# Two transformer layers, softmax then linear attention, each with a SwiGLU block

A Trainium2 kernel in raw Bass, and a series of changes to it. Each change is traced through the code, then its result is given.

The kernel runs two transformer layers on 4 sequences of 1024 tokens, with hand-placed semaphores ordering every engine. In layer 0 the tensor engine's `main(i)` interleaves, per pair of units and over 32 groups, the score products that feed the row maxima (`a_step`, PSUM banks 0 to 3), the scores for the exponential (`b_pair`, banks 4 and 5, and late in the last pair also 0 and 1) and the products with V (`pv`, banks 6 and 7). The vector engine takes the maxima and splits each into three parts, the scalar engine takes the exponentials, and the sync queue moves the stacked operands and the context through DRAM and copies the split maxima into `qb`. A startup loop runs the first 44 score steps together with the SwiGLU pieces after the first 20, and the last pair already projects the first sequence's context with `project_ctx(0, n)`. Counts such as `a_scores`, `max_taken`, `nm_step`, `exp_done`, `pv_done` and `cn_loaded` order each buffer's writers and readers.

## The inputs

The reference program's inputs, by name, type and shape:

~~~text
L0_attn_hidden_states: float32 [4, 1024, 128]
L0_attn_Wq: float32 [128, 128]
L0_attn_bq: float32 [128]
L0_attn_Wk: float32 [8, 128]
L0_attn_Wv: float32 [8, 128]
L0_attn_bv: float32 [8]
L0_attn_Wo: float32 [128, 128]
L0_attn_bo: float32 [128]
L0_ffn_w_gate: int32 [384, 128]
L0_ffn_w_up: int32 [384, 128]
L0_ffn_w_down: int32 [128, 384]
L1_attn_Wq: float32 [128, 128]
L1_attn_bq: float32 [128]
L1_attn_Wk: float32 [128, 128]
L1_attn_bk: float32 [128]
L1_attn_Wv: float32 [128, 128]
L1_attn_bv: float32 [128]
L1_attn_Wo: float32 [128, 128]
L1_attn_bo: float32 [128]
L1_attn_beta: float32 [1]
L1_ffn_w_gate: int32 [384, 128]
L1_ffn_w_up: int32 [384, 128]
L1_ffn_w_down: int32 [128, 384]
~~~

## The kernel

This version passes the check below. Parts that the changes do not touch are left out, as marked.

~~~python
import numpy as np
import concourse.bass as bass
from concourse import mybir
from contextlib import ExitStack
F32 = mybir.dt.float32
BF16 = mybir.dt.bfloat16
I32 = mybir.dt.int32
ACT = mybir.ActivationFunctionType
ALU = mybir.AluOpType
AX = mybir.AxisListType
ds = bass.ds
B, T, D = 4, 1024, 128
P = 128
H0, HD = 16, 8
HID, BLK = 384, 3
NT = B * T // P
TPC = 4
CH = TPC * P
NC = B * T // CH
EPS = 1e-5
W_SCALE = float(np.float32(1.0 / 127.0))
Q_SCALE = HD ** -0.5
HG = 2
HPG = H0 // HG
PAIRS = B * HG
UNITS = 2 * PAIRS
KT = T // P
GROUPS = KT * 2
A_STEPS = TPC * HPG
AHEAD = 12
ROWS = 9 * HD
MROWS = 3
ARENA = 44 * CH
W_Q0, W_O0, W_Q1, W_K1, W_V1, W_O1, W_KV0 = range(7)
W_GATE, W_UP, W_DOWN = (7, 16), (10, 19), (13, 22)
NW = 25
def build(nc, x_in, Wq0, bq0, Wk0, Wv0, bv0, Wo0, bo0, wg0, wu0, wd0,
          Wq1, bq1, Wk1, bk1, Wv1, bv1, Wo1, bo1, beta1, wg1, wu1, wd1, out):
    ctx = ExitStack()
    with ctx:
        def sb(name, shape, dt=F32):
            return ctx.enter_context(nc.sbuf_tensor(name, shape, dt))
        def sem(name):
            return ctx.enter_context(nc.semaphore(name))
        q_scr = nc.dram_tensor("q_scr", [3 * HD, PAIRS, HPG, T], BF16, kind="Internal").ap()
        k_scr = nc.dram_tensor("k_scr", [3, B, HG, 32, T], BF16, kind="Internal").ap()
        c_scr = nc.dram_tensor("c_scr", [PAIRS, 2, P, CH], F32, kind="Internal").ap()
        r_scr = nc.dram_tensor("r_scr", [PAIRS, 2, 4, 2, CH], F32, kind="Internal").ap()
        n_scr = nc.dram_tensor("n_scr", [PAIRS, P // HG, T], F32, kind="Internal").ap()
        k_rd = k_scr.rearrange("n b g r t -> n (b g) r t")
        c_rd = c_scr.rearrange("i u (g r) t -> i u g r t", r=32)
        xres = sb("xres", [P, NT, D])
        xnT = sb("xnT", [P, B * T])
        wT = sb("wT", [P, NW, D])
        ident = sb("ident", [P, P])
        ones = sb("ones", [P, CH])
        ones_row = sb("ones_row", [MROWS, T], BF16)
        bo_b = sb("bo_b", [P, 2, D])
        cols = sb("cols", [P, 24])
        bq0c, kvbc, bq1c, bk1c, bv1c = (cols[:, n:n + 1] for n in range(5))
        bq1s, bk1s, be = (cols[:, n:n + 1] for n in range(5, 8))
        q_bias, k_bias = cols[:, 8:9], cols[:, 9:10]
        nq_bias, nk_bias, nbe = (cols[:, n:n + 1] for n in range(10, 13))
        dq_b, dk_b = cols[:, 13:14], cols[:, 14:15]
        stats = sb("stats", [P, NT, 6])
        mv = sb("mv", [P, NT, 2])
        rstd = sb("rstd", [P, NT])
        vare = sb("vare", [P, NT])
        tmp32 = sb("tmp32", [P, NT])
        probs = sb("probs", [P, 2, 4, CH])
# ... lines 71 to 85 left out
        def carve(buffer, at):
            at = [at]
            def part(words):
                at[0] += words
                assert at[0] <= buffer.shape[-1], (at, buffer.shape)
                return buffer[:, at[0] - words:at[0]]
            return part
        part = carve(arena, 0)
        v_all = part(PAIRS * KT * 64).rearrange("p (i k s c) -> p i k s c", i=PAIRS, k=KT, s=2)
        qf = part(NC * CH).rearrange("p (c t) -> p c t", c=NC)
        nat_words = part(NW * D)
# ... lines 97 to 110 left out
        def two(n=1):
            return part(2 * n * CH).rearrange("p (s n t) -> p s n t", s=2, n=n)[:, :, 0 if n == 1 else slice(0, n), :]
# ... lines 113 to 121 left out
        ps = ctx.enter_context(nc.psum_tensor("ps", [P, 8, CH], F32))
# ... lines 123 to 200 left out
        def wait(eng, s, count):
            if not isinstance(count, int) or count > 0:
                eng.wait_ge(s, count)
        def address(eng, *aps):
            for ap in aps:
                if not isinstance(ap.offset, int):
                    eng.compute_val(ap.offset * mybir.dt.size(ap.dtype))
        def pairs(eng, body, first, last):
            for i in range(first):
                body(i)
            with eng.Fori(first, PAIRS - last) as i:
                body(i)
            for i in range(PAIRS - last, PAIRS):
                body(i)
        def batches(eng, body):
            body(0)
            with eng.Fori(1, B - 1) as b:
                body(b)
            body(B - 1)
        def is_first(b):
            return isinstance(b, int) and b == 0
        def is_last(b):
            return isinstance(b, int) and b == B - 1
        def is_last_pair(i):
            return isinstance(i, int) and i == PAIRS - 1
        def b_bank(i, g, k):
            if is_last_pair(i) and (g > A_OVER or g == A_OVER and k >= 2):
                return (4, 5, 0, 1)[k]
            return 4 + k % 2
        @block.sync
        def _(sp):
# ... lines 232 to 239 left out
            def store_q(c):
                b, tc = divmod(c, 2)
                sp.wait_ge(q_step, 4 * c + 4)
                for p in range(3):
                    dst = bass.AP(tensor=q_scr.tensor,
                                  offset=(p * HD * PAIRS + b * HG) * HPG * T + tc * CH,
                                  ap=[[T, H0], [PAIRS * HPG * T, HD], [1, CH]])
                    sp.dma_start(dst, q_parts[:, tc, p, :]).then_inc(q_stored[tc], 16)
            store_q(0)
# ... lines 249 to 252 left out
            def stacks(q_dst, k_dst, i, par):
                q_src = q_scr[:, ds(i, 1), :, par * CH:(par + 1) * CH].squeeze(1)
                moves = [(q_dst[24 * n:24 * n + 24, par, :, :], q_src) for n in range(3)]
                for n in range(3):
                    src = k_rd[n, ds(i, 1), 0:HD, :].squeeze(0).unsqueeze(0).broadcast_to([3, HD, T])
                    moves.append((k_dst[24 * n:24 * n + 24, par, :], src))
                address(sp, *(src for _, src in moves))
                return moves
            def load_a(i, par):
                u = 2 * i + par
                moves = stacks(qa, ka, i, par)
                wait(sp, a_scores, A_STEPS * (u - 1))
                for dst, src in moves:
                    sp.dma_start(dst, src).then_inc(a_in[par], 16)
            def load_b(i, par):
                u = 2 * i + par
                moves = stacks(qb, kb, i, par)
                moves.append((v_st[:, par, :, :, :].rearrange("p k s c -> p (k s c)"),
                              v_all[:, ds(i, 1), :, :, :].rearrange("p i k s c -> p (i k s c)")))
                wait(sp, pv_done, GROUPS * (u - 1))
                for dst, src in moves:
                    sp.dma_start(dst, src).then_inc(b_in[par], 16)
            def load_m(i, par):
                u = 2 * i + par
                sp.wait_ge(nm_step, 4 * u + 4)
                for p in range(MROWS):
                    sp.dma_start(qb[ROWS + p:ROWS + p + 1, par, :, :],
                                 nm_parts[:, par, p, :]).then_inc(m_in[par], 16)
            def store_ctx(i, par):
                dst = c_scr[ds(i, 1), par, :, :].squeeze(0)
                address(sp, dst)
                sp.wait_ge(ctx_taken, 2 * i + par + 1)
                sp.dma_start(dst, ctx_raw[:, par, :]).then_inc(ctx_stored[par], 16)
            def load_sums(p):
                src = c_scr[ds(p, 1), :, :, :]
                src = bass.AP(tensor=c_scr.tensor, offset=src.offset + 16 * CH,
                              ap=[[32 * CH, 8], [64, 16], [1, 64]])
                address(sp, src)
                for n in range(2):
                    sp.wait_ge(ctx_stored[n], 16 * (p + 1))
                sp.dma_start(sums[:, :], src).then_inc(sums_in, 16)
            def store_rsum(p):
                dst = r_scr[ds(p, 1)].squeeze(0).rearrange("u g s (a t) -> (u g s a) t", t=64)
                address(sp, dst)
                sp.wait_ge(rsum_ready, p + 1)
                sp.dma_start(dst, rsum[:, :]).then_inc(rsum_stored, 16)
            def load_ctx(p):
                moves = []
                for par in range(2):
                    for s in range(2):
                        rows = slice(32 * s, 32 * s + 32)
                        moves.append((ctx_in[rows, par, :], c_rd[ds(p, 1), par, :, 8 * s:8 * s + 8, :].squeeze(0)))
                        moves.append((rec_in[rows, par, :], r_scr[ds(p, 1), par, :, s, :].squeeze(0).unsqueeze(1)
                                      .broadcast_to([4, HD, CH])))
                address(sp, *(src for _, src in moves))
                sp.wait_ge(rsum_stored, 16 * (p + 1))
                for dst, src in moves:
                    sp.dma_start(dst, src).then_inc(ctx_loaded, 16)
            def store_ctx_n(p):
                dst = n_scr[ds(p, 1)].squeeze(0)
                address(sp, dst)
                sp.wait_ge(ctx_n_ready, p + 1)
                sp.dma_start(dst, ctx_n.rearrange("p u t -> p (u t)")).then_inc(ctx_n_stored, 16)
            sp.wait_ge(kb_ones, 32)
            load_a(0, 0)
            load_a(0, 1)
            sp.wait_ge(v_ones, 3)
            sp.wait_ge(v_all_ready, 8)
            load_b(0, 0)
            for c in range(2, NC):
                store_q(c)
            load_m(0, 0)
            for tc in range(2):
                sp.wait_ge(q_stored[tc], 48 * B)
            load_a(1, 0)
            def load_cn(b):
                src = n_scr[ds(2 * b, 2)].rearrange("i r t -> (i r) t")
                if b == 0:
                    sp.wait_ge(a_scores, A_STEPS * UNITS)
                sp.wait_ge(ctx_n_stored, 16 * min(2 * b + 2, PAIRS))
                wait(sp, proj_done, 2 * b)
                sp.dma_start(cn, src).then_inc(cn_loaded, 16)
            def during(i):
                last = isinstance(i, int) and i + 1 >= PAIRS
                last2 = isinstance(i, int) and i + 2 >= PAIRS
                if not is_first(i):
                    store_ctx(i - 1, 1)
                load_b(i, 1)
                if not is_first(i):
                    load_sums(i - 1)
                if not last:
                    load_a(i + 1, 1)
                if not is_first(i):
                    store_rsum(i - 1)
                if last:
                    load_cn(0)
                load_m(i, 1)
                if not is_first(i):
                    load_ctx(i - 1)
                store_ctx(i, 0)
                if not last:
                    load_b(i + 1, 0)
                if not last2:
                    load_a(i + 2, 0)
                if not is_first(i):
                    store_ctx_n(i - 1)
                if not last:
                    load_m(i + 1, 0)
            pairs(sp, during, 1, 2)
            def store(b, tc):
                dst = out[ds(b, 1), tc * CH:(tc + 1) * CH, :].squeeze(0).rearrange("(n p) d -> p n d", p=P)
                address(sp, dst)
                sp.wait_ge(x_added[1], 2 * b + tc + 1)
                sp.dma_start(dst, result[:, tc, :, :]).then_inc(out_stored[tc], 16)
            load_cn(1)
            store_ctx(PAIRS - 1, 1)
            load_sums(PAIRS - 1)
            store_rsum(PAIRS - 1)
            load_ctx(PAIRS - 1)
            store_ctx_n(PAIRS - 1)
            for b in range(2, B + 2):
                if b < B:
                    load_cn(b)
                for tc in range(2):
                    store(b - 2, tc)
            for tc in range(2):
                sp.wait_ge(out_stored[tc], 16 * B)
        def add_y0(pool, c):
            pool.wait_ge(y_taken, c + 1)
            pool.wait_ge(x_biased, c + 1)
            tiles = xres[:, TPC * c:TPC * (c + 1), :]
            nc.gpsimd.tensor_tensor(tiles, tiles, y_sb[:, c % 2, :].rearrange("p (n d) -> p n d", d=D),
                                    ALU.add).then_inc(x_added[0], 1)
        @block.gpsimd
        def _(pool):
            nc.gpsimd.memset(ident[:, :], 0.0).then_inc(ident_ready, 1)
            nc.gpsimd.memset(ones[:, :], 1.0).then_inc(consts_ready, 1)
            nc.gpsimd.memset(ones_row[:, :], 1.0).then_inc(consts_ready, 1)
            for stack in (qa, ka, qb, kb):
                nc.gpsimd.memset(stack[:].bitcast(F32), 0.0).then_inc(stack_zeros, 1)
# ... lines 393 to 405 left out
            def hidden(layer, c, tc, act_g, up, hid):
                wait(pool, y_done[layer], c - 1)
                for k in range(BLK):
                    n = BLK * c + k
                    slot = (BLK * tc + k) % 2
                    pool.wait_ge(gu_taken[layer], 2 * n + 2)
                    nc.gpsimd.tensor_tensor(hid[:, tc, k, :], act_g[:, slot, :], up[:, slot, :],
                                            ALU.mult).then_inc(h_ready[layer], 1)
# ... lines 414 to 418 left out
            def normalise(p):
                pool.wait_ge(ctx_loaded, 128 * (p + 1))
                wait(pool, ctx_n_stored, 16 * p)
                nc.gpsimd.tensor_tensor(ctx_n, ctx_in, rec_in, ALU.mult).then_inc(ctx_n_ready, 1)
            normalise(0)
            with pool.Fori(1, PAIRS) as p:
                normalise(p)
            def combine(b, tc):
# ... lines 427 to 437 left out
            def mix(b):
                for tc in range(2):
                    hidden(1, 2 * b + tc, tc, silu1, up1, hid1)
                    combine(b, tc)
            batches(pool, mix)
        @block.scalar
        def _(act):
# ... lines 445 to 454 left out
            def col(v):
                return v.rearrange("(d a) -> d a", a=1)
# ... lines 457 to 505 left out
            def take_y0(c):
                act.wait_ge(y_done[0], c + 1)
                wait(act, x_added[0], c - 1)
                nc.scalar.copy(y_sb[:, c % 2, :], ps[:, 6, :]).then_inc(y_taken, 1)
# ... lines 510 to 515 left out
            def std1(b):
                act.wait_ge(ln_step, LN_STEPS * b + bt + 1)
                nc.scalar.activation(rstd[:, 0:bt], vare[:, 0:bt], ACT.Sqrt).then_inc(std1_ready, 1)
            def take_xnT1(b):
                for n in range(2):
                    act.wait_ge(x1_turned, 2 * b + n + 1)
                    nc.scalar.copy(xnT[:, n * CH:(n + 1) * CH], ps[:, 3 - n, :]).then_inc(xnT1_ready, 1)
            def take_ctx(i, par):
                u = 2 * i + par
                act.wait_ge(pv_done, GROUPS * (u + 1))
                wait(act, ctx_stored[par], 16 * i)
                nc.scalar.copy(ctx_raw[:, par, :], ps[:, 6 + par, :]).then_inc(ctx_taken, 1)
            def exps(i):
                for g in range(2 * GROUPS):
                    n = 2 * GROUPS * i + g
                    if g == 1 and not (isinstance(i, int) and i == 0):
                        take_ctx(i - 1, 1)
                    if g == GROUPS + 1:
                        take_ctx(i, 0)
                    wait(act, pv_done, n - 1)
                    for k in range(4):
                        act.wait_ge(b_scores, 4 * n + k + 1)
                        nc.scalar.activation(probs[:, g % 2, k, :], ps[:, b_bank(i, g, k), :],
                                             ACT.Exp).then_inc(exp_done, 1)
                    if is_last_pair(i) and g == STD_AT:
                        std1(0)
                    if is_last_pair(i) and g == TURN_AT:
                        take_xnT1(0)
            pairs(act, exps, 1, 1)
            take_ctx(PAIRS - 1, 1)
            def mix(b):
                for tc in range(2):
# ... lines 548 to 558 left out
                    nc.scalar.activation(s_kn[:, tc, :], ps[:, 1, :], ACT.Sigmoid, bias=nk_bias,
                                         scale=nbe).then_inc(sig_ready, 1)
                    if tc == 1 and not is_last(b):
                        std1(b + 1)
                    silu_and_up(1, c, tc, GU1_BANKS, silu1, up1)
                if not is_last(b):
                    take_xnT1(b + 1)
            batches(act, mix)
        @block.vector
        def _(dve):
            nc.vector.memset(w_nat[:, W_KV0, :], 0.0)
            nc.vector.memset(cols[:, :], 0.0).then_inc(wz_ready, 1)
            def invert_std(r, v, t, s, n):
                nc.vector.reciprocal(r, r).then_inc(s, 1)
                dve.wait_ge(s, n + 1)
                nc.vector.tensor_tensor(t, r, r, ALU.mult).then_inc(s, 1)
                dve.wait_ge(s, n + 2)
                nc.vector.scalar_tensor_tensor(out=t, in0=t, scalar=-0.5, in1=v, op0=ALU.mult,
                                               op1=ALU.mult).then_inc(s, 1)
                dve.wait_ge(s, n + 3)
                nc.vector.scalar_tensor_tensor(out=r, in0=t, scalar=1.5, in1=r, op0=ALU.add,
                                               op1=ALU.mult).then_inc(s, 1)
                dve.wait_ge(s, n + 4)
# ... lines 582 to 615 left out
            def split_q(c):
                s = c % 2
                dve.wait_ge(q_f32, c + 1)
                wait(dve, q_stored[s], 48 * (c // 2))
                nc.vector.tensor_copy(q_parts[:, s, 0, :], qf[:, c, :]).then_inc(q_step, 1)
                dve.wait_ge(q_step, 4 * c + 1)
                nc.vector.tensor_tensor(q_rest[:, s, :], qf[:, c, :], q_parts[:, s, 0, :],
                                        ALU.subtract).then_inc(q_step, 1)
                dve.wait_ge(q_step, 4 * c + 2)
                nc.vector.tensor_copy(q_parts[:, s, 1, :], q_rest[:, s, :]).then_inc(q_step, 1)
                dve.wait_ge(q_step, 4 * c + 3)
                nc.vector.tensor_tensor(q_parts[:, s, 2, :], q_rest[:, s, :], q_parts[:, s, 1, :],
                                        ALU.subtract).then_inc(q_step, 1)
            split_q(0)
            split_q(1)
            dve.wait_ge(v_ones, 3)
            for h in range(2):
                dve.wait_ge(v_turned, h + 1)
                src = ps[:, 6 + h, :].rearrange("p (k b c) -> p b k c", b=B, c=32)[:, :, :, HD:2 * HD]
                for s in range(2):
                    for g in range(HG):
                        nc.vector.tensor_copy(v_all[:, g:PAIRS:HG, 4 * h:4 * h + 4, s, HD * s:HD * s + HD],
                                              src).then_inc(v_all_ready, 1)
            def max_step(a, pos):
                par, s = divmod(pos, A_STEPS)
                tt, h = divmod(s, HPG)
                dve.wait_ge(a_scores, a + 1)
                slot = 2 * (pos % 2)
                nc.vector.tensor_reduce(negmax[:, par, h, tt:tt + 1], ps[:, slot:slot + 2, :], AX.XY,
                                        ALU.max, negate=True).then_inc(max_taken, 1)
            def split_max(i, par, step):
                u = 2 * i + par
                src = ps[0:32, 6 + par, 0:P]
                parts = nm_parts[:, par, :, :]
                if step == 0:
                    wait(dve, m_in[par], 48 * i)
                    dve.wait_ge(negmax_turned, u + 1)
                    nc.vector.tensor_copy(parts[:, 0, :], src).then_inc(nm_step, 1)
                    return
                dve.wait_ge(nm_step, 4 * u + step)
                if step == 1:
                    nc.vector.tensor_tensor(nm_rest[:, :], src, parts[:, 0, :], ALU.subtract).then_inc(nm_step, 1)
                if step == 2:
                    nc.vector.tensor_copy(parts[:, 1, :], nm_rest[:, :]).then_inc(nm_step, 1)
                if step == 3:
                    nc.vector.tensor_tensor(parts[:, 2, :], nm_rest[:, :], parts[:, 1, :],
                                            ALU.subtract).then_inc(nm_step, 1)
            for a in range(START_A):
                max_step(a, a)
                if 0 <= a - TURN_MAX_FIRST - 1 < 4:
                    split_max(0, 0, a - TURN_MAX_FIRST - 1)
                if a % 4 == 1 and a // 4 + 2 < NC:
                    split_q(a // 4 + 2)
            def invert_sums(p):
                dve.wait_ge(sums_in, 16 * (p + 1))
                wait(dve, rsum_stored, 16 * p)
                nc.vector.reciprocal(rsum[:, :], sums[:, :]).then_inc(rsum_ready, 1)
            def maxima(i):
                for g in range(2 * GROUPS):
                    for r in range(2):
                        x = START_A + 2 * g + r
                        a = 2 * A_STEPS * i + x
                        if not (isinstance(a, int) and a >= UNITS * A_STEPS):
                            max_step(a, x % (2 * A_STEPS))
                        par, step = divmod(2 * (g - TURN_MAX) + r, 2 * GROUPS)
                        if 0 <= step < 4 and not (par and is_last_pair(i)):
                            split_max(i + par, 1 - par, step)
                    if g == 9 and not is_first(i):
                        invert_sums(i - 1)
            pairs(dve, maxima, 1, 1)
            dve.wait_ge(be_exp, 1)
            nc.vector.tensor_tensor(dq_b, bq1c, bq1s, ALU.subtract).then_inc(be_step, 1)
            nc.vector.tensor_tensor(dk_b, bk1c, bk1s, ALU.subtract).then_inc(be_step, 1)
            dve.wait_ge(be_step, 2)
            nc.vector.tensor_tensor(q_bias, dq_b, be, ALU.mult).then_inc(be_step, 1)
            nc.vector.tensor_tensor(k_bias, dk_b, be, ALU.mult).then_inc(be_step, 1)
            nc.vector.tensor_scalar(nbe, be, -1.0, None, ALU.mult).then_inc(be_step, 1)
            dve.wait_ge(be_step, 4)
            nc.vector.tensor_scalar(nq_bias, q_bias, -1.0, None, ALU.mult).then_inc(be_step, 1)
            nc.vector.tensor_scalar(nk_bias, k_bias, -1.0, None, ALU.mult).then_inc(be_step, 1)
            def add_proj(b, n):
                if n == 0:
                    wait(dve, xn1_ready, bt * b)
                    wait(dve, x1_biased, 2 * b)
                dve.wait_ge(proj_done, 2 * b + n + 1)
                nc.vector.tensor_tensor(x1[:, TPC * n:TPC * n + TPC, :], xres[:, ds(bt * b + TPC * n, TPC), :],
                                        ps[:, 3, :].rearrange("p (n d) -> p n d", d=D),
                                        ALU.add).then_inc(proj_added, 1)
            def statistics(b):
                dve.wait_ge(proj_added, 2 * b + 2)
                for t in range(bt):
                    nc.vector.bn_stats(stats1[:, t, :], x1[:, t, :]).then_inc(bn_step, 1)
                dve.wait_ge(bn_step, bt * (b + 1))
                for n in range(2):
                    nc.vector.tensor_tensor(xres[:, ds(bt * b + TPC * n, TPC), :], x1[:, TPC * n:TPC * n + TPC, :],
                                            bo_b[:, 1, :].unsqueeze(1).broadcast_to([P, TPC, D]),
                                            ALU.add).then_inc(x1_biased, 1)
                for t in range(bt):
                    nc.vector.bn_aggr(mv1[:, t, :], stats1[:, t, :]).then_inc(ln_step, 1)
                dve.wait_ge(ln_step, LN_STEPS * b + bt)
                nc.vector.tensor_scalar(vare[:, 0:bt], mv1[:, :, 1], EPS, None, ALU.add).then_inc(ln_step, 1)
            def normalise(b):
                dve.wait_ge(std1_ready, b + 1)
                invert_std(rstd[:, 0:bt], vare[:, 0:bt], tmp32[:, 0:bt], ln_step, LN_STEPS * b + bt + 1)
                wait(dve, x1_turned, 2 * b)
                for t in range(bt):
                    nc.vector.tensor_scalar(xn1[:, t, :], x1[:, t, :], mv1[:, t, 0:1], rstd[:, t:t + 1],
                                            ALU.subtract, ALU.mult).then_inc(xn1_ready, 1)
# ... lines 724 to 738 left out
            def divide(b, tc):
                c = 2 * b + tc
                dve.wait_ge(pool_step, 6 * c + 3)
                nc.vector.reciprocal(p4[:, tc, :], p3[:, tc, :]).then_inc(rden_ready, 1)
                dve.wait_ge(pool_step, 6 * c + 6)
                wait(dve, y_done[1], c - 1)
                dve.wait_ge(rden_ready, c + 1)
                nc.vector.tensor_tensor(attn[:, tc, :], p1[:, tc, :], p4[:, tc, :], ALU.mult).then_inc(attn_ready, 1)
            def add_y1(tc, b):
                wait(dve, out_stored[tc], 16 * b)
                dve.wait_ge(x1_biased, 2 * b + 2)
                dve.wait_ge(y_done[1], 2 * b + tc + 1)
                nc.vector.tensor_tensor(result[:, tc, :, :], xres[:, ds(bt * b + TPC * tc, TPC), :],
                                        ps[:, 7, :].rearrange("p (n d) -> p n d", d=D),
                                        ALU.add).then_inc(x_added[1], 1)
# ... lines 754 to 756 left out
            normalise(0)
            invert_sums(PAIRS - 1)
            def mix(b):
                if not is_last(b):
                    add_proj(b + 1, 0)
                linear_attention(b, 0)
                if not is_first(b):
                    divide(b - 1, 1)
                    add_y1(0, b - 1)
                if not is_last(b):
                    add_proj(b + 1, 1)
                    statistics(b + 1)
                linear_attention(b, 1)
                if not is_last(b):
                    normalise(b + 1)
                divide(b, 0)
                if not is_first(b):
                    add_y1(1, b - 1)
            batches(dve, mix)
# ... lines 776 to 779 left out
        def _(pe):
            def turn(dst, src):
                return nc.tensor.transpose(dst, src, ident[:, :])
# ... lines 783 to 785 left out
            for g in range((NW + 3) // 4):
# ... lines 787 to 789 left out
                for n in range(4 * g, min(4 * g + 4, NW)):
                    last = turn(ps[:, g % 2, (n % 4) * D:(n % 4 + 1) * D], w_nat[:, n, :])
                last.then_inc(w_turned, 1)
            for c in range(NC):
                pe.wait_ge(xn_ready, TPC * (c + 1))
                wait(pe, xnT_ready, c - 1)
                for n in range(TPC):
                    last = turn(ps[:, 2 + c % 2, n * P:(n + 1) * P], xn[:, TPC * c + n, :])
                last.then_inc(x_turned, 1)
            pe.wait_ge(w_ready, (NW + 3) // 4)
            pe.wait_ge(xnT_ready, NC)
            for h in range(2):
                for b in range(B):
                    last = nc.tensor.matmul(ps[32 * b:32 * b + 32, 6 + h, :], wT[:, W_KV0, 0:32],
                                            xnT[:, b * T + h * CH:b * T + (h + 1) * CH], start=True, stop=True)
                last.then_inc(kv_proj, 1)
            for c in range(NC):
                wait(pe, q_f32, c - 3)
                nc.tensor.matmul(ps[:, c % 4, :], wT[:, W_Q0, :], xnT[:, c * CH:(c + 1) * CH],
                                 start=True, stop=True).then_inc(q_proj, 1)
                if c == 3:
                    pe.wait_ge(kvT_ready, 2)
                    for h in range(2):
                        for n in range(4):
                            k = 4 * h + n
                            last = turn(ps[:, 6 + h, n * P:(n + 1) * P], kvT[:, k * P:(k + 1) * P])
                        last.then_inc(v_turned, 1)
            def gate_or_up(layer, n, at, bank, rhs):
                k, r = at // 2 % BLK, at % 2
                wait(pe, gu_taken[layer], n - 2)
                nc.tensor.matmul(ps[:, bank, :], wT[:, (W_GATE, W_UP)[r][layer] + k, :], rhs,
                                 start=True, stop=True).then_inc(gu_done[layer], 1)
            def swiglu0(n):
                c, r = divmod(n, 2 * BLK + TPC)
                if r < 2 * BLK and c < NC:
                    n = 2 * BLK * c + r
                    if n < 3:
                        pe.wait_ge(v_all_ready, 8)
                    gate_or_up(0, n, n % (4 * BLK), GU0_BANKS[n % 3], xnT[:, c * CH:(c + 1) * CH])
                elif r >= 2 * BLK and c > 0:
                    t = r - 2 * BLK
                    if t == 0:
                        pe.wait_ge(h_ready[0], BLK * c)
                        wait(pe, y_taken, c - 1)
                    for k in range(BLK):
                        last = nc.tensor.matmul(ps[:, 6, t * D:(t + 1) * D], hid0[:, (c - 1) % 2, k, t * P:(t + 1) * P],
                                                wT[:, W_DOWN[0] + k, :], start=(k == 0), stop=(k == BLK - 1))
                    if t == TPC - 1:
                        last.then_inc(y_done[0], 1)
            pieces = (NC + 1) * (2 * BLK + TPC)
            def project_ctx(b, n):
                if n == 0:
                    pe.wait_ge(cn_loaded, 16 * (b + 1))
                    wait(pe, xnT1_ready, 2 * b)
                else:
                    pe.wait_ge(proj_added, 2 * b + 1)
                for t in range(TPC):
                    last = nc.tensor.matmul(ps[:, 3, t * D:(t + 1) * D],
                                            cn[:, n * CH + t * P:n * CH + (t + 1) * P], wT[:, W_O0, :],
                                            start=True, stop=True)
                last.then_inc(proj_done, 1)
            def turn_xn1(b, n):
                pe.wait_ge(xn1_ready, bt * b + TPC * (n + 1))
                if n == 0:
                    pe.wait_ge(proj_added, 2 * b + 2)
                else:
                    wait(pe, kv_ready, 4 * b)
                for t in range(TPC):
                    last = turn(ps[:, 3 - n, t * P:(t + 1) * P], xn1[:, n * TPC + t, :])
                last.then_inc(x1_turned, 1)
            def a_step(a, pos, loads):
                par, s = divmod(pos, A_STEPS)
                tt, h = divmod(s, HPG)
                if s == 0:
                    pe.wait_ge(a_in[par], A_LOADS * (loads + 1))
                wait(pe, max_taken, a - 1)
                for half in range(2):
                    last = nc.tensor.matmul(ps[:, 2 * (pos % 2) + half, :], qa[:, par, h, tt * P:(tt + 1) * P],
                                            ka[:, par, half * CH:(half + 1) * CH], start=True, stop=True)
                last.then_inc(a_scores, 1)
            def turn_max(i, par):
                u = 2 * i + par
                pe.wait_ge(max_taken, A_STEPS * (u + 1))
                if is_first(u):
                    pe.wait_ge(y_taken, NC)
                wait(pe, ctx_taken, u - 1)
                turn(ps[0:32, 6 + par, 0:P], negmax[:, par, :, :].rearrange("p h t -> p (h t)")
                     ).then_inc(negmax_turned, 1)
            def b_pair(i, g, k2):
                n = 2 * GROUPS * i + g
                par, u_g = divmod(g, GROUPS)
                kt, slot = divmod(u_g, 2)
                if u_g == 0 and k2 == 0:
                    pe.wait_ge(b_in[par], B_LOADS * (i + 1))
                    pe.wait_ge(m_in[par], 48 * (i + 1))
                for j in range(2):
                    k = 2 * k2 + j
                    if is_last_pair(i) and (g > A_OVER or g == A_OVER and k2 == 1):
                        if g == A_OVER and j == 0:
                            pe.wait_ge(max_taken, A_STEPS * UNITS)
                        else:
                            wait(pe, exp_done, 4 * n + k - 3)
                    else:
                        wait(pe, exp_done, 4 * n + k - 1)
                    nc.tensor.matmul(ps[:, b_bank(i, g, k), :], kb[:, par, kt * P:(kt + 1) * P],
                                     qb[:, par, 4 * slot + 2 * k2 + j, :], start=True, stop=True
                                     ).then_inc(b_scores, 1)
            def pv(i, g):
                n = 2 * GROUPS * i + g
                par, u_g = divmod(g, GROUPS)
                kt, slot = divmod(u_g, 2)
                pe.wait_ge(exp_done, 4 * n + 4)
                if u_g == 0:
                    pe.wait_ge(nm_step, 4 * (2 * i + par) + 4)
                for q in range(4):
                    last = nc.tensor.matmul(ps[32 * q:32 * q + 32, 6 + par, :], v_st[:, par, kt, slot, :],
                                            probs[:, g % 2, q, :], start=(u_g == 0), stop=(u_g == GROUPS - 1))
                last.then_inc(pv_done, 1)
            pe.wait_ge(v_all_ready, 8)
            done = 0
            for n in range(PIECES_FIRST):
                swiglu0(n)
            done = PIECES_FIRST
            pe.wait_ge(q_f32, NC)
            for a in range(START_A):
                a_step(a, a, 0)
                upto = PIECES_FIRST + (pieces - PIECES_FIRST) * (a + 1) // PIECES_STEPS
                for n in range(done, min(upto, pieces)):
                    swiglu0(n)
                done = max(done, upto)
                if a == TURN_MAX_FIRST:
                    turn_max(0, 0)
            pe.wait_ge(kb_ones, 32)
            pe.wait_ge(gu_taken[0], 2 * BLK * NC)
            def main(i):
                for g in range(2 * GROUPS):
                    b_pair(i, g, 0)
                    if g > 0:
                        pv(i, g - 1)
                    elif not (isinstance(i, int) and i == 0):
                        pv(i - 1, 2 * GROUPS - 1)
                    b_pair(i, g, 1)
                    if g == TURN_MAX:
                        turn_max(i, 1)
                    if g == GROUPS + TURN_MAX and not is_last_pair(i):
                        turn_max(i + 1, 0)
                    if is_last_pair(i) and g in (PROJECT_AT, PROJECT_AT + 2):
                        project_ctx(0, (g - PROJECT_AT) // 2)
                    if is_last_pair(i) and g == TURN_AT:
                        for n in range(2):
                            turn_xn1(0, n)
                    for r in range(2):
                        x = START_A + 2 * g + r
                        a = 2 * A_STEPS * i + x
                        if isinstance(a, int) and a >= UNITS * A_STEPS:
                            continue
                        a_step(a, x % (2 * A_STEPS), i + 1)
            pairs(pe, main, 1, 1)
            pv(PAIRS - 1, 2 * GROUPS - 1)
            def qkv(b, tc):
                c = 2 * b + tc
                rhs = xnT[:, tc * CH:(tc + 1) * CH]
                if tc == 0:
                    pe.wait_ge(xnT1_ready, 2 * b + 2)
                if not is_first(c):
                    pe.wait_ge(sig_ready, 4 * c - 2)
                nc.tensor.matmul(ps[:, 0, :], wT[:, W_Q1, :], rhs, start=True, stop=True).then_inc(qk1_done, 1)
                wait(pe, sig_ready, 4 * c)
                nc.tensor.matmul(ps[:, 1, :], wT[:, W_K1, :], rhs, start=True, stop=True).then_inc(qk1_done, 1)
                wait(pe, kv_ready, 2 * c)
                nc.tensor.matmul(ps[:, 2, :], wT[:, W_V1, :], rhs, start=True, stop=True).then_inc(v1_done, 1)
            def gates_and_ups(b, tc):
                for r in range(2 * BLK):
                    at = 2 * BLK * tc + r
                    gate_or_up(1, 4 * BLK * b + at, at, GU1_BANKS[at % 3], xnT[:, tc * CH:(tc + 1) * CH])
            def project(b, tc):
                c = 2 * b + tc
                pe.wait_ge(h_ready[1], BLK * (c + 1))
                pe.wait_ge(attn_ready, c + 1)
                wait(pe, x_added[1], c)
                for n in range(TPC):
                    dst = ps[:, 7, n * D:(n + 1) * D]
                    for k in range(BLK):
                        nc.tensor.matmul(dst, hid1[:, tc, k, n * P:(n + 1) * P], wT[:, W_DOWN[1] + k, :],
                                         start=(k == 0), stop=False)
                    last = nc.tensor.matmul(dst, attn[:, tc, n * P:(n + 1) * P], wT[:, W_O1, :],
                                            start=False, stop=True)
                last.then_inc(y_done[1], 1)
            pe.wait_ge(ctx_taken, UNITS)
            pe.wait_ge(wdiff_ready, 6)
            def mix(b):
                qkv(b, 0)
                if not is_last(b):
                    project_ctx(b + 1, 0)
                if not is_first(b):
                    project(b - 1, 0)
                gates_and_ups(b, 0)
                if not is_last(b):
                    project_ctx(b + 1, 1)
                qkv(b, 1)
                if not is_first(b):
                    project(b - 1, 1)
                gates_and_ups(b, 1)
                if not is_last(b):
                    for n in range(2):
                        turn_xn1(b + 1, n)
            batches(pe, mix)
            for tc in range(2):
                project(B - 1, tc)
A_LOADS, B_LOADS = 16 * 6, 16 * 7
TURN_MAX_FIRST = A_STEPS + 2
START_A = A_STEPS + AHEAD
PIECES_STEPS = 32
PIECES_FIRST = 20
GU0_BANKS, GU1_BANKS = (4, 5, 7), (4, 5, 6)
TURN_MAX = 11
A_OVER = 11
PROJECT_AT, STD_AT, TURN_AT = 13, 17, 21
LN_STEPS = 2 * TPC + 1 + 4
_INS = ['L0_attn_hidden_states', 'L0_attn_Wq', 'L0_attn_bq', 'L0_attn_Wk', 'L0_attn_Wv', 'L0_attn_bv',
        'L0_attn_Wo', 'L0_attn_bo', 'L0_ffn_w_gate', 'L0_ffn_w_up', 'L0_ffn_w_down', 'L1_attn_Wq',
        'L1_attn_bq', 'L1_attn_Wk', 'L1_attn_bk', 'L1_attn_Wv', 'L1_attn_bv', 'L1_attn_Wo', 'L1_attn_bo',
        'L1_attn_beta', 'L1_ffn_w_gate', 'L1_ffn_w_up', 'L1_ffn_w_down']
def kernel(**inputs):
    import numpy as _np
    import concourse.bacc as _bacc
    from concourse import mybir as _mybir
    from concourse.bass_utils import run_bass_kernel_spmd as _run
    nc = _bacc.Bacc("TRN2", target_bir_lowering=False, num_devices=1)
    arrays, args = {}, []
    for name in _INS:
        a = _np.ascontiguousarray(inputs[name])
        arrays[f"in_{name}_dram"] = a
        args.append(nc.dram_tensor(f"in_{name}_dram", a.shape, _mybir.dt.from_np(a.dtype), kind="ExternalInput").ap())
    args.append(nc.dram_tensor("out_0_dram", (B, T, D), F32, kind="ExternalOutput").ap())
    build(nc, *args)
    r = _run(nc, [arrays], core_ids=[0])
    return r.results[0]["out_0_dram"]
~~~

## The check

Each version is built for the chip and then run in the instruction-level simulator with its race detector on. The run must end, and the outputs must be finite and agree with the reference within bounds. A version can fail by a data race (a PSUM bank conflict among them), a semaphore race, a deadlock, NaN or inf, wrong values, a read of memory that it has not written, or a refusal by the build. The simulator fills memory that was never written with NaN and refuses most reads of bytes that still belong to an earlier tile.

## Change 1, to the kernel above

~~~diff
--- before.py
+++ after.py
@@ -677,9 +677,10 @@
                         a = 2 * A_STEPS * i + x
                         if not (isinstance(a, int) and a >= UNITS * A_STEPS):
                             max_step(a, x % (2 * A_STEPS))
-                        par, step = divmod(2 * (g - TURN_MAX) + r, 2 * GROUPS)
-                        if 0 <= step < 4 and not (par and is_last_pair(i)):
-                            split_max(i + par, 1 - par, step)
+                        if g in (13, 14):
+                            split_max(i, 1, 2 * (g - 13) + r)
+                        if g in (29, 30) and not (isinstance(i, int) and i + 1 >= PAIRS):
+                            split_max(i + 1, 0, 2 * (g - 29) + r)
                     if g == 9 and not is_first(i):
                         invert_sums(i - 1)
             pairs(dve, maxima, 1, 1)
~~~

The vector engine now calls `split_max` at fixed groups 13, 14 and 29, 30 of `maxima`, in place of groups derived from `TURN_MAX`. Two things are to be checked: whether `nm_step` still reaches the counts awaited by `load_m` and `pv` without a cycle of waits, and whether each unit's four `split_max` steps run once, in order, with none past the last unit.

With `TURN_MAX` = 11 the tensor engine issues `turn_max(i, 1)` at `g` = 11 and `turn_max(i + 1, 0)` at `g` = 27. The maxima they need end at x = 63 and x = 95, in groups 9 and 25. `split_max` at 13 and 29 thus waits for transposes already queued. Step 3 follows x = 73 in group 14 or x = 105 in group 30 (both skipped in the last pair), whose `a_step` stands in the same group, and `nm_step` becomes 8i + 8 or 8i + 12. The tensor engine needs these later: through `m_in` in `b_pair` at `g` = 16 or the next pair's `g` = 0, then in `pv`, which also guards bank `6 + par`. In the last pair `load_cn(0)` precedes `load_m(7, 1)`, so `project_ctx(0, 0)` is not held. No circle forms.

`2 * (g - 13) + r` gives 0, 1, 2, 3 over groups 13 and 14, and the other expression does so over 29 and 30. Startup serves unit 0; par 1 is served for i = 0 to 7, par 0 of i + 1 for i = 0 to 6. That makes 16 units in ascending order and 64 increments, the count of `load_m(7, 1)`.

Verdict: it passes the check.

Result: the version passed the check.

## Change 2, on top of change 1

~~~diff
--- before.py
+++ after.py
@@ -27,7 +27,7 @@
 KT = T // P
 GROUPS = KT * 2
 A_STEPS = TPC * HPG
-AHEAD = 12
+AHEAD = 8
 ROWS = 9 * HD
 MROWS = 3
 ARENA = 44 * CH
@@ -344,11 +344,11 @@
                     load_a(i + 1, 1)
                 if not is_first(i):
                     store_rsum(i - 1)
-                if last:
-                    load_cn(0)
                 load_m(i, 1)
                 if not is_first(i):
                     load_ctx(i - 1)
+                if last:
+                    load_cn(0)
                 store_ctx(i, 0)
                 if not last:
                     load_b(i + 1, 0)
@@ -662,8 +662,8 @@
                                             ALU.subtract).then_inc(nm_step, 1)
             for a in range(START_A):
                 max_step(a, a)
-                if 0 <= a - TURN_MAX_FIRST - 1 < 4:
-                    split_max(0, 0, a - TURN_MAX_FIRST - 1)
+                if 3 <= a - A_STEPS < 7:
+                    split_max(0, 0, a - A_STEPS - 3)
                 if a % 4 == 1 and a // 4 + 2 < NC:
                     split_q(a // 4 + 2)
             def invert_sums(p):
@@ -914,11 +914,11 @@
             pe.wait_ge(q_f32, NC)
             for a in range(START_A):
                 a_step(a, a, 0)
-                upto = PIECES_FIRST + (pieces - PIECES_FIRST) * (a + 1) // PIECES_STEPS
+                upto = PIECES_FIRST + (pieces - PIECES_FIRST) * (a + 1) // A_STEPS
                 for n in range(done, min(upto, pieces)):
                     swiglu0(n)
                 done = max(done, upto)
-                if a == TURN_MAX_FIRST:
+                if a == A_STEPS + 1:
                     turn_max(0, 0)
             pe.wait_ge(kb_ones, 32)
             pe.wait_ge(gu_taken[0], 2 * BLK * NC)
@@ -930,9 +930,9 @@
                     elif not (isinstance(i, int) and i == 0):
                         pv(i - 1, 2 * GROUPS - 1)
                     b_pair(i, g, 1)
-                    if g == TURN_MAX:
+                    if g == 13:
                         turn_max(i, 1)
-                    if g == GROUPS + TURN_MAX and not is_last_pair(i):
+                    if g == 29 and not is_last_pair(i):
                         turn_max(i + 1, 0)
                     if is_last_pair(i) and g in (PROJECT_AT, PROJECT_AT + 2):
                         project_ctx(0, (g - PROJECT_AT) // 2)
@@ -998,14 +998,11 @@
             for tc in range(2):
                 project(B - 1, tc)
 A_LOADS, B_LOADS = 16 * 6, 16 * 7
-TURN_MAX_FIRST = A_STEPS + 2
 START_A = A_STEPS + AHEAD
-PIECES_STEPS = 32
 PIECES_FIRST = 20
 GU0_BANKS, GU1_BANKS = (4, 5, 7), (4, 5, 6)
-TURN_MAX = 11
-A_OVER = 11
-PROJECT_AT, STD_AT, TURN_AT = 13, 17, 21
+A_OVER = 13
+PROJECT_AT, STD_AT, TURN_AT = 15, 19, 23
 LN_STEPS = 2 * TPC + 1 + 4
 _INS = ['L0_attn_hidden_states', 'L0_attn_Wq', 'L0_attn_bq', 'L0_attn_Wk', 'L0_attn_Wv', 'L0_attn_bv',
         'L0_attn_Wo', 'L0_attn_bo', 'L0_ffn_w_gate', 'L0_ffn_w_up', 'L0_ffn_w_down', 'L1_attn_Wq',
~~~

`AHEAD` falls to 8, the turn, split, projection and `A_OVER` positions become later groups or literals (the startup turn comes one step earlier), and `load_cn(0)` moves behind `load_ctx(i - 1)`. Two things are to be checked: whether the last `a_step` and its `max_step` finish with PSUM banks 0 to 3 before `b_pair` and `project_ctx` reuse them, and whether the sync queue's new wait order stays free of a cycle with `project_ctx`.

`START_A` is now 40, so in the last pair a = 448 + 40 + 2g + r reaches 511 at `g` = 11, r = 1. Positions 62 and 63 use banks 0, 1 and 2, 3. `b_bank` first returns 0 at `g` = 13, k = 2, where `b_pair` waits for `max_taken` at 512, the increment of `max_step(511)`. `project_ctx(0, 0)` writes bank 3 at `g` = 15, behind that wait on the same queue. From group 14 on, `exp_done` at 4n + k - 3 covers the previous group's use of the same bank. The turns at 13 and 29 need x = 63 and x = 95, from groups 11 and 27. The startup turn, now after `a_step(33)`, needs `max_taken` at 32, which that step has awaited, and `y_taken` at 8, whose pieces are all queued by a = 31.

In `during(7)`, `load_m(7, 1)` needs `nm_step` at 64, from the turn at `g` = 13 and the splits at 13 and 14. `load_ctx(6)` needs `rsum_stored` at 112, which rests on `invert_sums(6)` at `g` = 9. `load_cn(0)` needs `a_scores` at 512, from `g` = 11, and `ctx_n_stored` at 32, from `during(1)` and `during(2)`. For b = 0 it waits for no `proj_done`. Every supplier precedes the wait on `cn_loaded` at `g` = 15, so no cycle closes.

Verdict: it passes the check.

Result: the version passed the check.

## Change 3, to the kernel above

~~~diff
--- before.py
+++ after.py
@@ -917,7 +917,7 @@
                 for n in range(done, min(upto, pieces)):
                     swiglu0(n)
                 done = max(done, upto)
-                if a == TURN_MAX_FIRST:
+                if a == A_STEPS + 1:
                     turn_max(0, 0)
             pe.wait_ge(kb_ones, 32)
             pe.wait_ge(gu_taken[0], 2 * BLK * NC)
~~~

The tensor engine's startup loop now issues `turn_max(0, 0)` after `a_step` number `A_STEPS + 1` instead of number `TURN_MAX_FIRST`. Two things are to be checked: whether its waits on `max_taken` and `y_taken` can be met by work already issued at that point, and whether bank 6 of `ps` stays untouched by other writers from that transpose until `split_max(0, 0, ...)` has read it.

`A_STEPS + 1` is 33, one below `TURN_MAX_FIRST` = 34. `turn_max(0, 0)` waits for `max_taken` at 32, which `a_step(33)` just ahead of it has already awaited as `a - 1`. It also waits for `y_taken` at 8. At a = 31 `upto` is 20 + 70 = 90, so all pieces, with the eighth `y_done[0]`, are queued earlier. `take_y0` and `add_y0` wait on `y_done`, `x_added`, `y_taken` and `x_biased`. Only `a_step(34)` and `max_step(34)` newly fall behind the transpose, and they raise `a_scores` and `max_taken`, none of those counts. The `ctx_taken` wait has count -1 and emits nothing. The waits can be met.

Bank 6 held the down products, and `y_taken` at 8 means that the scalar engine has copied them all. After that `a_step` writes banks 0 to 3 and `b_pair` banks 4 and 5. `split_max(0, 0, ...)` runs at a = 35 to 38; its first step waits for `negmax_turned` at 1, and steps 0 and 1 read bank 6. The next writer, `pv(0, 0)`, waits for `nm_step` at 4, which step 3 supplies. The bank is safe until read.

Verdict: it passes the check.

Result: the version passed the check.
